# A change to a kernel

A Trainium2 kernel in Tile. Each change is traced through the code before it is run; then its result is given, and at the end why.

## The inputs

From the reference program:

~~~python
kernel_name = 'mk_gnn_preln_d1_gnn_r8_884bc8'
~~~

The reference program's inputs, by name, type and shape:

~~~text
x: float32 [12500, 128]
src: int32 [400000]
dst: int32 [400000]
edge_attr_32: float32 [400000, 32]
edge_weight1: float32 [400000, 1]
node_vec1: float32 [12500, 1]
L0_gnn_w_src: float32 [128, 128]
L0_gnn_b_src: float32 [128]
L0_gnn_w_dst: float32 [128, 128]
L0_gnn_fc_w1: float32 [32, 64]
L0_gnn_fc_b1: float32 [64]
L0_gnn_fc_w2: float32 [64, 64]
L0_gnn_fc_b2: float32 [64]
L0_gnn_fc_w3: float32 [64, 128]
L0_gnn_fc_b3: float32 [128]
L0_gnn_w_sep: float32 [128, 256]
L0_gnn_b_sep: float32 [256]
L0_gnn_alpha_dot: float32 [1, 8, 16]
L0_gnn_w_proj: float32 [128, 128]
L0_gnn_b_proj: float32 [128]
~~~

## The kernel

This version passes the check below. Parts that the changes do not touch are left out, as marked.

~~~python
from contextlib import ExitStack
import numpy as np
import concourse.bass as bass
import concourse.tile as tile
from concourse import mybir
from concourse.bass import ds
from concourse.masks import make_identity
from concourse._compat import with_exitstack
F32 = mybir.dt.float32
BF16 = mybir.dt.bfloat16
I32 = mybir.dt.int32
AF = mybir.ActivationFunctionType
ALU = mybir.AluOpType
AX = mybir.AxisListType
PSUM = bass.MemoryType.PSUM
DRAM = bass.MemoryType.DRAM
P = 128
C = 128
H = 8
RAD = 32
BANK = 512
FC = 64
ROW = C + H
# ... lines 24 to 27 left out
TPI = 125
SORT_T = 25
CH = 4
GRP = 16
T = 128
TS = 4
SEC = T * TS
W = 64
PR = 2 * SEC
MP = 8
MQ = 2 * MP
LAG = 13
@with_exitstack
def gnn_kernel(ctx: ExitStack, tc: tile.TileContext, a: dict, out: bass.AP):
    nc = tc.nc
    x, src, dst = a["x"], a["src"], a["dst"]
    ea, ew = a["edge_attr_32"], a["edge_weight1"]
    N, E = x.shape[0], src.shape[0]
    NB = -(-N // P)
    NT = E // P
    RC = E // RP
# ... lines 49 to 54 stand in the diff
    const = ctx.enter_context(tc.tile_pool(name="const", bufs=1))
    t_src = dram.tile([N, C], F32, name="t_src")
    t_dst = dram.tile([N + W, C], F32, name="t_dst")
    agg = dram.tile([N + W, ROW], F32, name="agg")
    xb = dram.tile([N, C], F32, name="xb")
    win = dram.tile([NS * W, ROW], F32, name="win")
    obs_d = dram.tile([2 * NS, ROW], F32, name="obs_d")
    ends_d = dram.tile([1, 2 * NS + 2], I32, name="ends_d")
    max_d = dram.tile([H, 2 * NS], F32, name="max_d")
    sc_d = [dram.tile([MP // 2, P, SEC], F32, name=f"sc_d{i}") for i in range(2)]
    dstp = dram.tile([E + 2, 1], I32, name="dstp")
    same = dram.tile([1, NX + 1], BF16, name="same")
    src_s = dram.tile([E, 1], I32, name="src_s")
    ew_s = dram.tile([E, 1], F32, name="ew_s")
    ea_s = dram.tile([E, RAD], F32, name="ea_s")
    NF = N // P
    tail = N - NF * P
    assert NB == NF + 1
    XG = 14
    groups = [(t, min(t + XG, NF)) for t in range(0, NF, XG)]
    x_v = x[0:NF * P, :].rearrange("(p t) c -> p t c", t=NF)
    xb_v = xb[0:NF * P, :].rearrange("(p t) c -> p t c", t=NF)
    quads = [(t, min(t + 4, NB)) for t in range(0, NB, 4)]
    Q = len(quads)
    def rows(t):
        return P if t < NF else tail
    def blocks(t0, t1):
        return [(P, t0, min(t1, NF))] * (t0 < NF) + [(tail, NF, NB)] * (t1 > NF)
    ident = const.tile([P, P], F32, name="ident")
    make_identity(nc, ident)
# ... lines 85 to 90 left out
    bad = const.tile([1, 1], I32, name="bad")
# ... lines 92 to 98 left out
    nc.vector.tensor_scalar(part8, part, float(H), None, op0=ALU.mult)
# ... lines 100 to 104 left out
    nc.vector.scalar_tensor_tensor(spread, below, float(H), above, op0=ALU.is_lt, op1=ALU.mult)
    zc = 5
    assert N % RP == 0 and N // RP % zc == 0
    z = const.tile([RP, zc * ROW], F32, name="z")
    nc.gpsimd.memset(z, 0.0)
    base = const.tile([1, 2, NP], I32, name="base")
    def zero(i):
        av = agg[0:N, :].rearrange("(p t) c -> p (t c)", p=RP)
        nc.sync.dma_start(out=av[:, i * zc * ROW:(i + 1) * zc * ROW], in_=z)
        if i == 0:
            nc.sync.dma_start(out=agg[N:N + W, :], in_=z[:W, 0:ROW])
    NZ = N // RP // zc
    def mark():
        with tc.tile_pool(name="mark", bufs=1) as mp:
            cur = mp.tile([RP, RC], I32, name="cur")
            prev = mp.tile([RP, RC], I32, name="prev")
# ... lines 121 to 126 left out
    with tc.tile_pool(name="node", bufs=2) as np_, tc.tile_pool(name="node1", bufs=1) as n1, \
            tc.tile_pool(name="node_ps", bufs=2, space=PSUM) as nps, tc.manual_schedule():
        x_all = n1.tile([P, NB, C], F32, name="x_all")
        w_nodes = n1.tile([P, 2, C], F32, name="w_nodes")
        nc.scalar.dma_start(out=w_nodes[:, 0, :], in_=a["w_src"])
        nc.scalar.dma_start(out=w_nodes[:, 1, :], in_=a["w_dst"])
        for t0, t1 in groups:
            nc.sync.dma_start(out=x_all[:, t0:t1, :], in_=x_v[:, t0:t1, :])
        nc.vector.memset(x_all[:, NF, :], 0.0)
        nc.sync.dma_start(out=x_all[:tail, NF, :], in_=x[NF * P:, :])
        w1b = const.tile([P, P], F32, name="w1b")
        nc.vector.memset(w1b, 0.0)
        w2b = const.tile([P, P], F32, name="w2b")
        w3b = const.tile([P, C], F32, name="w3b")
        b12 = const.tile([P, 2], F32, name="b12")
        CC = E // P
        ones_b = n1.tile([P, 1], BF16, name="ones_b")
        nc.vector.memset(ones_b, 1.0)
        cur = n1.tile([P, CC + 1], I32, name="cur")
# ... lines 146 to 151 stand in the diff
            ("fc_w2", [FC, FC]), ("fc_b2", [FC, 1]), ("fc_w3", [FC, C]), ("fc_b3", [C, 1]), ("w_a", [C, C]),
            ("b_a", [C, 1]), ("w_v", [C, C]), ("w_proj", [C, C]), ("b_proj", [P, C]), ("b_v", [C, 1]))}
        b_n, dot, heads, w1, b1, w2, b2, w3, b3, w_a, b_a, w_v, w_proj, b_out, b_v = wt.values()
        def load_targets():
            nc.sync.dma_start(out=cur[:, 1:CC + 1], in_=dst.rearrange("(p c) -> p c", p=P))
# ... lines 157 to 162 stand in the diff
                    at.tensor, at.offset, [[34 * SEC // 2, h], [SEC, 17], [SEC - 1, 2]]))
                at = dst[h * 17 * SEC:h * 17 * SEC + 1]
                nc.sync.dma_start(out=ends[h:NH, 0:16, :], in_=bass.AP(
                    at.tensor, at.offset, [[1, 1], [SEC, 16], [SEC - 1, 2]]))
                at = dst[(NS - 1) * SEC:(NS - 1) * SEC + 1]
                nc.sync.dma_start(out=ends[h:NH, 16, :], in_=bass.AP(
                    at.tensor, at.offset, [[1, 1], [E - 1 - (NS - 1) * SEC, 2]]))
        def weights_list():
            pairs = []
            for name, t in wt.items():
# ... lines 173 to 175 left out
                elif name == "b_proj":
                    ap = ap.to_broadcast([P, C])
                pairs.append((t, ap))
            for f in range(2):
# ... lines 180 to 182 left out
                s = slice(f * FC, (f + 1) * FC)
# ... lines 184 to 187 left out
        mv = n1.tile([P, NB, 3], F32, name="mv")
        assert NB % 2 == 0
        rstd = n1.tile([P, NB], F32, name="rstd")
        shift = n1.tile([P, NB], F32, name="shift")
        hs, mds = {}, {}
        def stats(t0, t1):
            for t in range(t0, t1, 2):
                nc.vector.bn_stats(mv[:, t:t + 2, :].rearrange("p u v -> p (u v)"),
                                   x_all[:, t:t + 2, :].rearrange("p u c -> p c u"))
        def scales(t0, t1):
            s = slice(t0, t1)
            nc.scalar.activation(rstd[:, s], mv[:, s, 2], AF.Sqrt, bias=eps, scale=1.0 / C)
            nc.vector.reciprocal(rstd[:, s], rstd[:, s])
            nc.vector.scalar_tensor_tensor(shift[:, s], mv[:, s, 1], -1.0, rstd[:, s],
                                           op0=ALU.mult, op1=ALU.mult)
        def norm(i):
            t0, t1 = quads[i]
            hs[i] = np_.tile([P, 4, C], F32, name="h", bufs=4)
            for t in range(t0, t1):
                n = rows(t)
# ... lines 208 to 210 left out
                else:
                    nc.gpsimd.tensor_scalar(hs[i][:n, t - t0, :], x_all[:n, t, :], rstd[:n, t:t + 1],
                                            shift[:n, t:t + 1], op0=ALU.mult, op1=ALU.add)
        def turn(i):
            t0, t1 = quads[i]
            h = hs.pop(i)
            pt = nps.tile([P, 4, P], F32, name="pt")
            for t in range(t0, t1):
                n = rows(t)
                nc.tensor.transpose(pt[:, t - t0, :n], h[:n, t - t0, :], ident[:n, :n])
            w = (t1 - t0 - 1) * P + rows(t1 - 1)
            nc.vector.tensor_scalar(x_all[:, t0:t1, :].rearrange("p u n -> p (u n)")[:, :w],
                                    pt.rearrange("p u n -> p (u n)")[:, :w], 0.0, None, op0=ALU.max)
        def products(i, k):
            t0, t1 = quads[i]
            pm = nps.tile([P, 4, C], F32, name="pm", bufs=4)
            for t in range(t0, t1):
                n = rows(t)
# ... lines 229 to 233 left out
            for n, u0, u1 in blocks(t0, t1):
                nc.scalar.copy(ms[:n, u + u0 - t0:u + u1 - t0, :], pm[:n, u0 - t0:u1 - t0])
            if k and i % 2 == 0 and i + 1 < Q:
                return
            table = (t_src, t_dst)[k]
            tv = table[0:NF * P, :].rearrange("(p t) c -> p t c", t=NF)
            t0 -= u
            f1 = min(t1, NF)
            if t0 < f1:
                nc.sync.dma_start(out=tv[:, t0:f1, :], in_=ms[:, 0:f1 - t0, :])
            if t1 > NF:
                nc.sync.dma_start(out=table[NF * P:N, :], in_=ms[:tail, NF - t0, :])
        idx0 = const.tile([P, P], I32, name="idx0")
        def first():
            ri = n1.tile([P, P], I32, name="ri")
            nc.sync.dma_start(out=ri, in_=src.rearrange("(t p) -> t p", p=P)[0:P, :])
            rows_0 = n1.tile([P, P], F32, name="rows_0")
            nc.vector.tensor_copy(rows_0, ri)
            pt = nps.tile([P, P], F32, name="tot", bufs=1)
            nc.tensor.transpose(pt, rows_0, ident)
            nc.vector.tensor_copy(idx0, pt)
        gt = n1.tile([P, CC], BF16, name="gt")
# ... lines 256 to 258 left out
        def fits():
            cnt = n1.tile([P, 1], F32, name="cnt")
            nc.vector.memset(cnt, 0.0)
            span = n1.tile([NH, 17], F32, name="span")
            nc.vector.tensor_sub(span, ends[:, :, 1], ends[:, :, 0])
            nc.vector.tensor_scalar(span, span, float(W - 1), None, op0=ALU.is_ge)
            nc.vector.tensor_reduce(cnt[:NH, :], span, AX.X, ALU.add)
            tot = nps.tile([1, BANK], F32, name="tot", bufs=1)
            for o in range(0, CC, BANK):
                w = min(BANK, CC - o)
                nc.tensor.matmul(tot[:, :w], ones_b, gt[:, o:o + w], start=(o == 0), stop=False,
                                 skip_group_check=True)
# ... lines 271 to 277 stand in the diff
            nc.vector.memset(none, -1)
            nc.sync.dma_start(out=ends_d[:, 0:1], in_=none[:, 0:1])
            nc.sync.dma_start(out=ends_d[:, 2 * NS + 1:2 * NS + 2], in_=none[:, 1:2])
            nc.sync.dma_start(out=t_dst[N:N + W, :], in_=z[:W, 0:C])
            nc.sync.dma_start(out=eb.rearrange("p s i -> p (s i)"),
                              in_=ends_d[0:1, 1:2 * NS + 1].to_broadcast([P, 2 * NS]))
        NE = 2 * NS
        NC = -(-NE // P)
        ids = const.tile([P, NC], I32, name="ids")
        def places():
            to = n1.tile([NC, 2, P], I32, name="to")
            nc.vector.memset(to, -1)
            for j in range(2):
                nc.sync.dma_start(out=to[0:NC - 1, j, :], in_=ends_d[:, 1 + j:1 + j + (NC - 1) * P]
                                  .rearrange("o (g p) -> (o g) p", p=P))
                nc.sync.dma_start(out=to[NC - 1:NC, j, 0:NE - (NC - 1) * P],
                                  in_=ends_d[:, 1 + j + (NC - 1) * P:1 + j + NE])
            on = n1.tile([NC, P], F32, name="on")
            nc.vector.tensor_tensor(on, to[:, 0, :], to[:, 1, :], op=ALU.is_equal)
            nc.vector.scalar_tensor_tensor(on, on, SKIP, to[:, 0, :], op0=ALU.mult, op1=ALU.add)
            pt = nps.tile([P, NC], F32, name="pb", bufs=1)
            nc.tensor.transpose(pt, on, ident[:NC, :NC])
            nc.vector.tensor_copy(ids, pt)
# ... lines 301 to 303 left out
        tgt = const.tile([P, NP], F32, name="tgt")
        far = const.tile([P, NS], BF16, name="far")
        bare = const.tile([P, ROW], F32, name="bare")
        nc.vector.memset(bare, 0.0)
        def cuts():
            nc.vector.tensor_scalar(w_score, heads, dot, 0.8, op0=ALU.mult, op1=ALU.mult)
            nc.vector.memset(w_s, 0.0)
            nc.vector.tensor_copy(w_s[:, 0:H], w_score[:, 0:C:C // H])
            bvb = n1.tile([C, P], F32, name="bvb")
            nc.vector.tensor_copy(bvb, b_v.to_broadcast([C, P]))
            pv = nps.tile([P, 4, P], F32, name="pt")
            nc.tensor.matmul(pv[:, 0, :], bvb, w_proj, start=True, stop=True)
            nc.vector.tensor_add(b_out, pv[:, 0, :], b_out)
            nc.tensor.transpose(pv[:, 1, :], bvb, ident)
            nc.vector.tensor_scalar(bare[:, 0:C], pv[:, 1, :], -1e-16, None, op0=ALU.mult)
            nc.vector.tensor_copy(z.rearrange("p (t c) -> p t c", c=ROW),
                                  bare[:RP].unsqueeze(1).to_broadcast([RP, zc, ROW]))
# ... lines 321 to 327 left out
            for f in range(2):
                q = slice(f * W, (f + 1) * W)
                nc.vector.tensor_scalar(tgt[q, :], eb[q, f::2, 0], part[q, :], float(f * W),
                                        op0=ALU.add, op1=ALU.subtract)
            places()
            sm = n1.tile([P, CC], BF16, name="sm")
            for j in range(4):
                s_ = slice(j * CC // 4, (j + 1) * CC // 4)
# ... lines 336 to 338 left out
            more = n1.tile([1, NX + 1 - E], BF16, name="more")
            nc.vector.memset(more, RESTART)
            nc.sync.dma_start(out=same[:, E:NX + 1], in_=more)
        for i in range(3):
            stats(*quads[i])
            scales(*quads[i])
            norm(i)
            if i == 0:
                turn(0)
        for i in (3, 4):
            stats(*quads[i])
        scales(quads[3][0], quads[4][1])
        more = iter(weights_list())
        for i in range(Q):
            if i + 1 < Q:
                turn(i + 1)
            if i + 3 < Q:
# ... lines 356 to 359 left out
            if i + 5 < Q:
                stats(*quads[i + 5])
            if i % 2 and i + 4 < Q:
                scales(quads[i + 4][0], quads[min(i + 5, Q - 1)][1])
# ... lines 364 to 367 left out
            if i >= 3:
                for load in (next(more, None), next(more, None)):
# ... lines 370 to 375 left out
        for i in range(Q - 4, Q):
# ... lines 377 to 379 left out
    def edges(src_r, ew_r, ea_t, key):
        dst_r = dstp[1:E + 1, :].rearrange("(t p) o -> t (p o)", p=P)
        nxt_r = dstp[2:E + 2, :].rearrange("(t p) o -> t (p o)", p=P)
        group = f"scatter_{key}"
        with tc.tile_pool(name=f"idx_{key}", bufs=1) as ip, \
                tc.tile_pool(name=f"ld_{key}", bufs=3) as lp, \
                tc.tile_pool(name=f"gt_{key}", bufs=6) as gp, \
                tc.tile_pool(name=f"sb_{key}", bufs=2) as sp, \
                tc.tile_pool(name=f"ps_{key}", bufs=2, space=PSUM) as pp, \
                tc.For_i(0, NT // TPI, 1, name=f"edges_{key}") as it:
            rows = ip.tile([TPI, 4, P], F32, name="rows")
# ... lines 391 to 408 left out
            def loads(g):
                t0, n = g * GRP, min(GRP, TPI - g * GRP)
                e_t = lp.tile([P, GRP, RAD], F32, name="e_t")
# ... lines 412 to 418 left out
            def gather(c):
                t0, n = chunks[c]
                gs = gp.tile([P, CH, C], F32, name="gs")
# ... lines 422 to 429 left out
            def front(c):
                t0, n = chunks[c]
                w = n * P
                e_t, _ = loaded[t0 // GRP]
                gs, gd = gathered.pop(c)
# ... lines 435 to 458 left out
                p3 = pp.tile([C, CH * P], F32, name="mlp")
# ... lines 460 to 464 left out
                pa = pp.tile([C, CH * P], F32, name="msg")
# ... lines 466 to 474 left out
            def scores(c):
# ... lines 476 to 478 left out
                _, s_t = loaded[t0 // GRP]
# ... lines 480 to 483 left out
                if c:
                    last, lw = states[c - 1][0], chunks[c - 1][1] * P
# ... lines 486 to 498 left out
            def sums(c):
# ... lines 500 to 502 left out
                V = pp.tile([C, CH * P], F32, name="sv")
# ... lines 504 to 506 left out
                if c:
                    last, lw = states[c - 1][0], chunks[c - 1][1] * P
# ... lines 509 to 517 left out
            def send(c):
# ... lines 519 to 530 left out
                for j in range(n):
                    st = nc.gpsimd.indirect_dma_start(
# ... lines 533 to 537 left out
            NC = len(chunks)
# ... lines 539 to 562 left out
    def sort():
# ... lines 564 to 567 left out
        T = SORT_T
        with tc.tile_pool(name="so1", bufs=1) as k1, tc.tile_pool(name="so2", bufs=2) as k2, \
                tc.tile_pool(name="so_ps", bufs=1, space=PSUM) as kp:
# ... lines 571 to 582 left out
            def columns(it, more):
# ... lines 584 to 588 left out
                rows = k2.tile([T, 5, P], F32, name="rows")
# ... lines 590 to 623 left out
            low = kp.tile([P, NB], F32, name="pg")
            nc.tensor.matmul(low, above, place, start=True, stop=True)
            nc.vector.tensor_add(place, low, exc)
            with tc.For_i(0, NT // T, 1, name="place") as it:
# ... lines 628 to 630 left out
                e_t = k2.tile([P, T, RAD], F32, name="e_t")
                nc.sync.dma_start(out=e_t, in_=ea_t[:, ds(it * T, T), :])
                for t in range(T):
                    lo, hi = digits(cols, t)
                    lp = kp.tile([P, P], F32, name="lp")
# ... lines 636 to 662 left out
    def windows():
# ... lines 664 to 668 left out
        with tc.tile_pool(name="ps", bufs=1, space=PSUM) as pp, \
                tc.manual_schedule(), ExitStack() as held, ExitStack() as work:
            lp = held.enter_context(tc.tile_pool(name="ld", bufs=2, side="right"))
            sp = work.enter_context(tc.tile_pool(name="wk2", bufs=2))
# ... lines 673 to 675 left out
            eTs, h1s, h2s, ohT, m3, mr, mTs, als, S_all, sms, Ps, Pem, pvx, ohs, accs, xs, Ms, pms, p3s, rads, rel, locs, made = (
# ... lines 677 to 693 left out
            def prep_make(u):
                ri, rb = made[u]
                rows = lp.tile([P, P], F32, name="rows", bufs=1)
# ... lines 697 to 702 left out
            def prep_turn(u):
                rows = made.pop(u)
                pt = half
# ... lines 706 to 714 left out
                e_g[k] = lp.tile([T, 2, TS * RAD], F32, name="e_t", bufs=4)
# ... lines 716 to 757 left out
            def gather(k, f):
                gs = lp.tile([P, TS, C], F32, name=f"gs{f}", bufs=3)
# ... lines 760 to 769 left out
                pe = pp.tile([P, 2, T], F32, name="m1")
# ... lines 771 to 775 left out
                p1 = [pp.tile([P, 2 * T], F32, name="m1"), half[:, 0:2 * T]]
# ... lines 777 to 785 left out
                p2 = pp.tile([P, 2, BANK], F32, name="p3")
# ... lines 787 to 802 left out
                p3s[k] = pp.tile([C, 2, BANK], F32, name="p3")
# ... lines 804 to 806 left out
            def radial(k):
                p3 = p3s.pop(k)
# ... lines 809 to 814 left out
            def sources(k, f):
                pms[k, f] = pp.tile([C, SEC], F32, name=f"pm{f}")
                gs = gath.pop((k, f))
# ... lines 818 to 833 left out
            def alphas(k, f):
                pa = pp.tile([C, SEC], F32, name="pa")
# ... lines 836 to 839 left out
                return pa[:, 0:n], sl[:, 0:n]
            def alphas_sum(k, f, pa, sl):
                al = sp.tile([C, SEC], F32, name="al", bufs=6)[:, 0:tiles(k, f) * T]
                nc.vector.scalar_tensor_tensor(al, pa, 0.25, sl, op0=ALU.mult, op1=ALU.add)
                als[2 * k + f] = al
            def scores(k):
                ps = pp.tile([P, SEC], F32, name="m1")
                js = range(4 if has(k) else 2)
                ns = [tiles(k - 1 + j // 2, j % 2) * T for j in js]
                for j in js:
                    nc.tensor.matmul(ps[32 * j:32 * j + 32, 0:ns[j]], w_s, als.pop(2 * k - 2 + j),
# ... lines 851 to 853 left out
                if m == LAST_M:
                    if b == 0:
                        S_all[m] = sp.tile([P, SEC], F32, name="S")
                        nc.vector.memset(S_all[m], 0.0)
                    for j0 in range(0, len(ns), 2):
                        for n0, n1, j1 in ((0, ns[j0 + 1], j0 + 2), (ns[j0 + 1], ns[j0], j0 + 1)):
                            if n0 < n1:
                                q = slice(32 * j0, 32 * j1)
                                nc.scalar.activation(Sp[q, n0:n1], ps[q, n0:n1], AF.Identity, bias=b_s[q], scale=1.0)
                    for j in js:
                        q = 32 * b + H * j
                        nc.sync.dma_start(out=S_all[m][q:q + H, 0:ns[j]], in_=Sp[32 * j:32 * j + H, 0:ns[j]])
# ... lines 866 to 868 left out
                if b == MP // 2 - 1:
                    S_all[m] = sp.tile([P, SEC], F32, name="S")
                    at = sc_d[m % 2][0]
                    at = bass.AP(at.tensor, at.offset, [[32 * SEC, MQ], [SEC, H], [1, SEC]])
# ... lines 873 to 877 left out
            def spread_marks(m, o):
                pt = pp.tile([P, SEC], F32, name="m1")
                nc.tensor.matmul(pt, spread, sms[m][:, o:o + SEC], start=True, stop=True)
                return pt
            def softmax_up(m):
                Ms[m] = sp.tile([P, 2, SEC], F32, name="M")
                nc.vector.tensor_tensor_scan(Ms[m][:, 0, :], spread_marks(m, 0), S_all[m], RESTART,
                                             op0=ALU.add, op1=ALU.max)
            def softmax_down(m):
                M = Ms[m]
                nc.vector.tensor_tensor_scan(M[:, 1, ::-1], spread_marks(m, 1)[:, ::-1], M[:, 0, ::-1], RESTART,
                                             op0=ALU.add, op1=ALU.max)
            def softmax_exp(m):
# ... lines 891 to 894 left out
                with nc.allow_non_contiguous_dma(reason="the maxima at the sections' ends"):
                    n = min(MQ, NS - m * MQ)
                    whole = MQ if n == MQ else n - 1
                    for e, q0, q1, o in ((0, 0, n, 0), (1, 0, whole, SEC - 1),
                                         (1, whole, n, E - 1 - (NS - 1) * SEC)):
                        if q1 > q0:
                            at = max_d[0:1, (m * MQ + q0) * 2 + e:(m * MQ + q0) * 2 + e + 1]
                            at = bass.AP(at.tensor, at.offset, [[2, q1 - q0], [2 * NS, H], [1, 1]])
                            nc.sync.dma_start(out=at, in_=M[q0 * H:q1 * H, 1, o:o + 1])
            def softmax_T(m, i):
                pt = half[:T, :].rearrange("p (t q) -> p t q", t=TS // 2)
                t0 = i * (TS // 2)
                for t in range(TS // 2):
                    nc.tensor.transpose(pt[:, t, :], Ps[m][:, (t0 + t) * T:(t0 + t + 1) * T], ident)
                if i == 0:
                    Pem[m] = sp.tile([T, TS, MQ, H], F32, name="Pem")
                nc.scalar.copy(Pem[m][:, t0:t0 + TS // 2].rearrange("p t q h -> p t (q h)"), pt)
            def weights(c):
                pvx[c] = sp.tile([T, 2, TS, ROW], F32, name="pvx", bufs=3)
                q = c % MP * 2
                for f in range(2):
                    nc.scalar.copy(pvx[c][:, f, :, C:ROW], Pem[c // MP][:, :, q + f, :])
            def one_hot(c):
                loc = locs[c // 16]
                ohs[c] = sp.tile([T, 8, W], F32, name="oh", bufs=2)
                t0 = c % 16 * 8
                nc.vector.tensor_tensor(
                    ohs[c][:, :, 0:W - 1], lane[:T, 0:W - 1].unsqueeze(1).to_broadcast([T, 8, W - 1]),
                    loc[:, t0:t0 + 8].unsqueeze(2).to_broadcast([T, 8, W - 1]), op=ALU.is_equal)
                nc.vector.tensor_tensor(
                    ohs[c][:, :, W - 1].rearrange("p (f t) -> p f t", f=2),
                    loc[:, t0:t0 + 8].rearrange("p (f t) -> p f t", f=2),
                    far[:T, 2 * c:2 * c + 2].unsqueeze(2).to_broadcast([T, 2, TS]), op=ALU.is_equal)
            def values(c, f):
                V = pp.tile([T, TS, C], F32, name="V") if c < NP - LAG else \
                    pp.tile([T, TS, C], F32, name=f"pm{f}")
                n = tiles(c, f)
                for t in range(n):
                    o = f * SEC + t * T
                    nc.tensor.matmul(V[:, t, :], mTs[c][:, o:o + T], w_v, start=True, stop=True)
                q = c % MP * 2 + f
                nc.vector.tensor_mul(
                    pvx[c][:, f, 0:n, 0:C].rearrange("p t (h k) -> p t h k", h=H),
                    V[:, 0:n, :].rearrange("p t (h k) -> p t h k", h=H),
                    Pem[c // MP][:, 0:n, q, :].unsqueeze(3).to_broadcast([T, n, H, C // H]))
            def sums(c):
                acc = half[:, 0:ROW]
                for t in range(TS):
                    for f in range(2):
                        n = tiles(c, f)
                        if t < n:
                            nc.tensor.matmul(acc[f * W:(f + 1) * W, :], ohs[c][:, f * TS + t, :],
                                             pvx[c][:, f, t, :], start=(t == 0), stop=(t == n - 1),
                                             skip_group_check=True)
                ob = sp.tile([P, ROW], F32, name="ob", bufs=3)
                nc.vector.tensor_add(ob, acc, bare)
# ... lines 951 to 961 stand in the diff
                    o = quads[i][0]
                    nc.sync.dma_start(out=xs[i][:n, t0 - o:t1 - o, :],
                                      in_=x_v[:, t0:t1, :] if n == P else x[NF * P:N, :].unsqueeze(1))
            def add_x(i):
                t = xs.pop(i)
                for n, t0, t1 in blocks(*quads[i]):
                    u = t[:n, t0 - quads[i][0]:t1 - quads[i][0], :]
                    for j in range(t1 - t0):
                        nc.vector.tensor_add(u[:, j, :], u[:, j, :], b_out[:n])
                    nc.sync.dma_start(out=xb_v[:, t0:t1, :] if n == P else xb[NF * P:N, :].unsqueeze(1), in_=u)
            LAST_M = (NP - 1) // MP
            rows_w = win.rearrange("(s w) c -> s w c", w=W)
            nodes, differ, cuts, mxs, ups, des, rrs, tots = ({} for _ in range(8))
            SB = P // 4
            LATE = SB + LAG + 2
            def width(g):
                return min(P, NE - g * P)
            def small():
                return half.rearrange("p (k q) -> p k q", k=2)
            def block_load(g):
                w, e0 = width(g), g * P
                nodes[g] = sp.tile([P, P + 2], I32, name="node", bufs=1)
                nc.sync.dma_start(out=nodes[g][:, 0:w + 2], in_=ends_d[0:1, e0:e0 + w + 2].to_broadcast([P, w + 2]))
                mxs[g] = sp.tile([P, P], F32, name="mx", bufs=2)
                at = max_d[0:1, e0:e0 + 1]
                nc.sync.dma_start(out=mxs[g][:, 0:w], in_=bass.AP(
                    at.tensor, at.offset, [[NE, H], [0, C // H], [1, w]]))
            def block_rows(g):
                q = width(g) // 2
                s = g * (P // 2)
                rrs[g] = sp.tile([P, ROW], F32, name="rr", bufs=1)
                for i in range(2):
                    nc.sync.dma_start(out=rrs[g][i * q:(i + 1) * q, :], in_=rows_w[s:s + q, i * (W - 1), :])
            def block_maxima(g):
                w, node = width(g), nodes.pop(g)
# ... lines 997 to 1005 left out
                nc.vector.tensor_tensor_scan(ups[g][:, 1:1 + w], cuts[g][:, 0:w], mxs[g][:, 0:w],
                                             ups[g][:, 0:1] if g else RESTART, op0=ALU.add, op1=ALU.max)
            def block_factors(g):
                w, up, mx = width(g), ups[g], mxs[g][:, 0:width(g)]
                de = des[g] = sp.tile([P, P], F32, name="de", bufs=2)[:, 0:w]
                nc.vector.tensor_add(de, up[:, 0:w], cuts.pop(g)[:, 0:w])
# ... lines 1012 to 1015 left out
                nc.vector.tensor_mul(mx[:, 1:w:2], mx[:, 1:w:2], differ.pop(g)[:, 1:w:2])
            def block_columns(g):
                w, rr = width(g), rrs.pop(g)
                rx = sp.tile([P, C], F32, name="rx", bufs=1)
                nc.scalar.copy(rx[:w].rearrange("p (h k) -> p h k", h=H),
                               rr[:w, C:ROW].unsqueeze(2).to_broadcast([w, H, C // H]))
                pt = small()
                nc.tensor.transpose(pt[:, 0, 0:w], rr[:w, 0:C], ident[:w, :w])
                nc.tensor.transpose(pt[:, 1, 0:w], rx[:w, :], ident[:w, :w])
                mx = mxs.pop(g)
                tots[g] = [sp.tile([P, P], F32, name=n, bufs=2) for n in ("rn", "rd")]
                for k, r in enumerate(tots[g]):
                    nc.vector.tensor_mul(r[:, 0:w].rearrange("p (s i) -> p i s", i=2),
                                         pt[:, k, 0:w].rearrange("p (i s) -> p i s", i=2),
                                         mx[:, 0:w].rearrange("p (s i) -> p i s", i=2))
            def block_totals(g):
                w, de = width(g), des.pop(g)
                for k, r in enumerate(tots[g]):
                    nc.vector.tensor_tensor_scan(r[:, 0:w], de, r[:, 0:w],
                                                 tots[g - 1][k][:, P - 1:P] if g else 0.0, op0=ALU.mult, op1=ALU.add)
            def block_rows_out(g, ob):
                w = width(g)
                po = small().rearrange("p k q -> p (k q)")
                nc.tensor.transpose(po[:w, 0:C], tots[g][0][:, 0:w], ident)
                nc.tensor.matmul(po[:w, C:ROW], tots[g][1][:, 0:w], ident[:, 0:P:P // H], start=True, stop=True)
                nc.scalar.copy(ob[:w, :], po[:w, 0:ROW])
            def block_out(g):
                ob = sp.tile([P, ROW], F32, name="obk", bufs=1)
                block_rows_out(g, ob)
                nc.sync.dma_start(out=obs_d[g * P:(g + 1) * P, :], in_=ob)
            def scatter(g):
                w = width(g)
                st = nc.gpsimd.indirect_dma_start(
                    out=agg[0:N, :], in_=comb[g][:w, :], in_offset=None,
                    out_offset=bass.IndirectOffsetOnAxis(ap=ids[:w, g:g + 1], axis=0),
# ... lines 1051 to 1060 stand in the diff
            def has(k):
                return 0 <= k < NP
            prep[0] = idx0
            for k in range(2):
                load_e(k)
            def step(k):
                c = k - LAG
                if has(c - 2) and k <= NP:
                    store_win(c - 2)
# ... lines 1070 to 1082 left out
                if has(c - 2) and k <= NP:
# ... lines 1084 to 1094 left out
                if 0 <= i < Q and q == 0:
                    load_x(i)
                if 0 <= i < Q and q == 7:
                    add_x(i)
                if k % 16 == LAG - 1 and has(k - LAG + 1):
# ... lines 1100 to 1103 left out
                if k >= NP:
                    m, r = LAST_M + 1, k - NP + 1
# ... lines 1106 to 1118 left out
                if has(k + 1):
                    split_md(k + 1, 2)
                if has(k + 2):
                    mlp1(k + 2)
                if has(k):
                    mlp3(k)
                if has(k + 1):
                    one_hot_T(k + 1)
                if has(k):
# ... lines 1128 to 1134 stand in the diff
                if has(c):
                    one_hot(c)
                if 0 <= k - 2 < NP - 1 and k % 2 == 1:
                    scores(k - 2)
                if k == NP:
                    alphas_sum(k - 1, 1, *alphas(k - 1, 1))
                    scores(k)
                if has(c):
                    values(c, 1)
                if has(k - MP) and r == 4:
                    softmax_T(m - 1, 0)
                if has(k - 1) and k < NP:
# ... lines 1147 to 1157 left out
                if has(k - 1) and k < NP:
# ... lines 1159 to 1162 left out
                    mlp2(k + 1)
                if has(k - MP) and r == 4:
                    softmax_T(m - 1, 1)
                if has(k - MP):
                    if r == 2:
                        softmax_up(m - 1)
                    elif r == 3:
                        softmax_down(m - 1)
                        softmax_exp(m - 1)
# ... lines 1172 to 1187 stand in the diff
                2: lambda: block_factors(last - 1),
                5: lambda: block_load(last),
                6: lambda: block_maxima(last),
                7: lambda: (block_factors(last), block_rows(last - 1)),
# ... lines 1192 to 1197 stand in the diff
                step(k)
# ... lines 1199 to 1281 stand in the diff
    with fit.Else():
        for i in range(NZ):
            zero(i)
        with tc.tile_pool(name="none", bufs=1) as op:
            none = op.tile([1, 1], I32, name="none")
            nc.vector.memset(none, -1)
            nc.sync.dma_start(out=dstp[0:1, :], in_=none)
            nc.sync.dma_start(out=dstp[E + 1:E + 2, :], in_=none)
        with tc.tile_pool(name="bias", bufs=1) as op:
            bias = op.tile([RP, C], F32, name="bias")
            nc.sync.dma_start(out=bias, in_=a["b_src"].to_broadcast([RP, C]))
            td = op.tile([RP, N // RP, C], F32, name="td")
            tv = t_dst[0:N, :].rearrange("(p t) c -> p t c", p=RP)
            nc.sync.dma_start(out=td, in_=tv)
            nc.vector.tensor_tensor(td, td, bias.unsqueeze(1).to_broadcast([RP, N // RP, C]), op=ALU.add)
            nc.sync.dma_start(out=tv, in_=td)
            xt = op.tile([RP, N // RP, C], F32, name="xt")
            nc.sync.dma_start(out=xt, in_=x.rearrange("(p t) c -> p t c", p=RP))
            nc.vector.tensor_tensor(xt, xt, b_out[:RP].unsqueeze(1).to_broadcast([RP, N // RP, C]), op=ALU.add)
            nc.sync.dma_start(out=xb.rearrange("(p t) c -> p t c", p=RP), in_=xt)
        sort()
# ... lines 1303 to 1315 stand in the diff
    def rows(v):
        return np.ascontiguousarray(v)
    g = {k.removeprefix("L0_gnn_"): np.asarray(v) for k, v in inputs.items()}
    w_sep = g["w_sep"].reshape(C, H, 2, C // H)
    b_sep = g["b_sep"].reshape(H, 2, C // H)
    head = np.arange(C) // (C // H)
    given = {
        "x": g["x"], "src": g["src"], "dst": g["dst"],
# ... lines 1324 to 1332 left out
        "w_proj": g["w_proj"], "b_proj": g["b_proj"].reshape(1, C),
# ... lines 1334 to 1336 left out
    for name, v in given.items():
        arrays[f"in_{name}"] = rows(v)
# ... lines 1339 to 1343 left out
~~~

## The check

Each version is built for the chip and then run in the instruction-level simulator with its race detector on. The run must end, and the outputs must be finite and agree with the reference within bounds. A version can fail by a data race, a semaphore race, a deadlock, NaN or inf, wrong values, a read of memory that it has not written, or a refusal by the build. The simulator fills memory that was never written with NaN and refuses most reads of bytes that still belong to an earlier tile. Tile gives a tile its slot at its first write; tiles of one tag take their slots in the order in which the code first writes them, while other ready work may be reordered; a deadlock over slots is found when the kernel is built.

## Change 1, to the kernel above

~~~diff
--- before.py
+++ after.py
@@ -49,6 +49,9 @@
     NS = -(-E // SEC)
     NP = NS // 2
     NX = -(-NP // MP) * MP * PR
+    NU = 25
+    EARLY_1, EARLY = 20, 23
+    EARLY_S = [(-(-2 * NS // P) - i) * (P // 2) for i in (2, 1)]
     assert NT * P == E and RC * RP == E and NT % TPI == 0 and NT % SORT_T == 0
     assert NB <= P and N < SKIP and E % T == 0 and NS % 34 == 0 and NP % 2 == 1
     dram = ctx.enter_context(tc.tile_pool(name="dram", bufs=1, space=DRAM))
@@ -146,6 +149,7 @@
         nc.vector.memset(cur[0:1, 0:1], -1)
         NH = NS // 17
         ends = n1.tile([NH, 17, 2], I32, name="ends")
+        lim = n1.tile([1, 2], I32, name="lim")
         eb = n1.tile([P, NS, 2], I32, name="eb")
         wt = {name: const.tile(shape, F32, name="c_" + name) for name, shape in (
             ("b_src", [C, 1]), ("dot", [C, 1]), ("heads", [C, C]), ("fc_w1", [RAD, FC]), ("fc_b1", [FC, 1]),
@@ -157,6 +161,8 @@
             at = dst[CC - 1:CC]
             with nc.allow_non_contiguous_dma(reason="single targets"):
                 nc.sync.dma_start(out=cur[1:P, 0:1], in_=bass.AP(at.tensor, at.offset, [[CC, P - 1], [1, 1]]))
+                for i, s in enumerate(EARLY_S):
+                    nc.sync.dma_start(out=lim[:, i:i + 1], in_=dst[s * SEC:s * SEC + 1].unsqueeze(1))
                 at = dst[0:1]
                 h = NH - 1
                 nc.sync.dma_start(out=ends[0:h], in_=bass.AP(
@@ -271,7 +277,11 @@
             nc.tensor.matmul(tot[:, 0:1], cnt, ones[:, 0:1], start=False, stop=True, skip_group_check=True)
             sum_ = n1.tile([1, 1], F32, name="sum_")
             nc.vector.tensor_reduce(sum_, tot, AX.X, ALU.add)
-            nc.vector.tensor_copy(bad, sum_)
+            low = n1.tile([1, 2], F32, name="low")
+            for i, u in enumerate((EARLY_1, EARLY)):
+                nc.vector.tensor_scalar(low[:, i:i + 1], lim[:, i:i + 1], float(u * (N // NU)), None, op0=ALU.is_lt)
+            nc.vector.tensor_add(sum_, low[:, 0:1], sum_)
+            nc.vector.tensor_add(bad, low[:, 1:2], sum_)
             nc.sync.dma_start(out=ends_d[:, 1:2 * NS + 1].rearrange("o (p c) -> (o p) c", p=NH),
                               in_=ends.rearrange("p s i -> p (s i)"))
             none = n1.tile([1, 2], I32, name="none")
@@ -951,11 +961,21 @@
                 accs[c] = ob
             def store_win(c):
                 nc.sync.dma_start(out=win[c * P:(c + 1) * P, :], in_=accs[c])
+            def order(ins, s):
+                i = 1 if s < EARLY_S[0] else 2 if s < EARLY_S[1] else 3
+                for j in (1, 2):
+                    if j < i:
+                        tc.declare_no_dep(ins, group=f"early_{j}", reason="its rows follow those of the earlier sections")
+                    if i <= j:
+                        tc.declare_no_dep(ins, group=f"later_{j}", reason="its rows precede those of the later sections")
+                if i < 3:
+                    tc.add_to_no_dep_group(f"early_{i}", ins)
+                if i > 1:
+                    tc.add_to_no_dep_group(f"later_{i - 1}", ins)
             def store(c, f):
                 at = nc.sync.value_load(base[0:1, f, c:c + 1])
                 st = nc.sync.dma_start(out=agg[ds(at, W - 1), :], in_=accs[c][f * W:(f + 1) * W - 1, :])
-                if 2 * c + 1 >= (NC - 1) * (P // 2):
-                    tc.declare_no_dep(st.ins, group="combined", reason="its rows follow those of the blocks")
+                order(st.ins, 2 * c)
             def load_x(i):
                 xs[i] = lp.tile([P, 4, C], F32, name="xs", bufs=1)
                 for n, t0, t1 in blocks(*quads[i]):
@@ -1051,10 +1071,8 @@
                     bounds_check=N - 1, oob_is_err=False)
                 tc.declare_no_dep(st.ins, group="combined", reason="each node's row is written once")
                 tc.add_to_no_dep_group("combined", st.ins)
+                order(st.ins, g * (P // 2))
             comb = {}
-            def combined(g):
-                comb[g] = tail_pool.tile([P, ROW], F32, name="comb", bufs=2)
-                return comb[g]
             stages = {0: lambda g: (block_load(g), block_rows(g)), 2: block_maxima, 4: block_factors,
                       5: block_columns, 6: block_totals, 8: block_out}
             assert LAST_M * MP == (NC - 1) * SB and NP - LAST_M * MP < MP and LATE + (NC - 3) * SB + 8 < NP
@@ -1128,7 +1146,9 @@
                     radial(k)
                 if has(c - 1):
                     sums(c - 1)
-                    if k >= NP:
+                    if k == NP + LAG:
+                        last_rows_2()
+                    elif k >= NP:
                         store_win(c - 1)
                         store(c - 1, 0)
                         store(c - 1, 1)
@@ -1172,16 +1192,41 @@
                 j, o = divmod(k - LATE, SB)
                 if 0 <= j < NC - 2 and o in stages:
                     stages[o](j)
+            def bring(j):
+                g0, g1 = 3 * j, min(3 * j + 3, NC - 2)
+                t = lp.tile([P, 3, ROW], F32, name="e_t", bufs=4)
+                nc.sync.dma_start(out=t[:, 0:g1 - g0, :],
+                                  in_=obs_d[g0 * P:g1 * P, :].rearrange("(g p) c -> p g c", p=P))
+                for g in range(g0, g1):
+                    comb[g] = t[:, g - g0, :]
+            assert NC - 2 <= 12
             for k in range(-5, NP):
                 step(k)
+                if 0 <= k - (NP - 6) < 4:
+                    bring(k - (NP - 6))
+                if k == NP - 3:
+                    for g in range(NC - 2):
+                        scatter(g)
             held.close()
-            tail_pool = held.enter_context(tc.tile_pool(name="fin1", bufs=1, side="right"))
-            x_fin = tail_pool.tile([P, NB, C], F32, name="x_fin")
-            x_loads = load_xb(x_fin)
+            fin = held.enter_context(tc.tile_pool(name="fin", bufs=2, side="right"))
             last = NC - 1
+            un = Units(fin, 8, 9, lambda u: pp.tile([P, 4, P], F32, name=("V", "pa")[u % 2]),
+                       lambda u: pp.tile([P, 4, C], F32, name=("p3", "m1")[u % 2]))
             def out_rows(g):
-                block_rows_out(g, combined(g))
+                comb[g] = fin.tile([P, ROW], F32, name="comb")
+                block_rows_out(g, comb[g])
                 scatter(g)
+            def last_rows():
+                q, s = width(last) // 2, last * (P // 2)
+                rrs[last] = sp.tile([P, ROW], F32, name="rr", bufs=1)
+                for i in range(2):
+                    nc.sync.dma_start(out=rrs[last][i * q:(i + 1) * q - 2, :],
+                                      in_=rows_w[s:s + q - 2, i * (W - 1), :])
+            def last_rows_2():
+                q = width(last) // 2
+                for i in range(2):
+                    nc.sync.dma_start(out=rrs[last][(i + 1) * q - 2:(i + 1) * q, :],
+                                      in_=accs[NP - 1][i * (W - 1):i * (W - 1) + W + 1:W, :])
             jobs = {
                 0: lambda: block_load(last - 1),
                 1: lambda: block_maxima(last - 1),
@@ -1192,6 +1237,7 @@
                 8: lambda: block_columns(last - 1),
                 9: lambda: block_totals(last - 1),
                 10: lambda: out_rows(last - 1),
+                11: last_rows,
             }
             assert SB * (NC - 1) + LAG + 1 == NP + 7
             for k in range(NP, NP + LAG + 1):
@@ -1199,83 +1245,83 @@
                 j = k - NP
                 if j in jobs:
                     jobs[j]()
-                if 0 <= j - 2 < NC - 2:
-                    nc.sync.dma_start(out=combined(j - 2), in_=obs_d[(j - 2) * P:(j - 1) * P, :])
-                    scatter(j - 2)
-                if j >= 3:
-                    next(x_loads, None)
-            for _ in x_loads:
-                pass
-            block_rows(last)
+                if j == 0:
+                    un.load_x(0, 3)
+                    for u in range(7):
+                        un.load_g(u)
+                if j == 1:
+                    un.quotients(0)
+                    un.quotients(1)
+                    un.turn(0)
+                if j >= 2:
+                    un.run(1 + j % 2, EARLY)
+            un.run(1, EARLY)
             block_columns(last)
+            un.run(1, EARLY)
             block_totals(last)
             out_rows(last)
+            un.run(NU, EARLY)
             work.close()
-            with tc.tile_pool(name="fin", bufs=3) as fp:
-                final(fp, x_fin, lambda i: pp.tile([P, 4, P], F32, name=("pm0", "pm1", "V")[i % 3]),
-                      lambda i: pp.tile([P, 4, C], F32, name=("p3", "pa", "m1")[i % 3]))
-    XQ = 12
-    out_v = out[0:NF * P, :].rearrange("(p t) c -> p t c", t=NF)
-    agg_v = agg[0:NF * P, :].rearrange("(p t) c -> p t c", t=NF)
-    def load_xb(x_fin):
-        for t0, t1 in groups:
-            nc.scalar.dma_start(out=x_fin[:, t0:t1, :], in_=xb_v[:, t0:t1, :])
-            yield
-        nc.scalar.dma_start(out=x_fin[:tail, NF, :], in_=xb[NF * P:N, :])
-        yield
-    def final(fp, x_fin, turned, product):
-        starts = list(range(0, NB, XQ))
-        gs, qs, qTs = {}, {}, {}
-        def load_g(i):
-            gs[i] = fp.tile([P, XQ, ROW], F32, name="g", bufs=len(starts))
-            for n, t0, t1 in blocks(starts[i], min(starts[i] + XQ, NB)):
-                o = starts[i]
-                nc.sync.dma_start(out=gs[i][:n, t0 - o:t1 - o, :],
-                                  in_=agg_v[:, t0:t1, :] if n == P else agg[NF * P:N, :].unsqueeze(1))
-        def quotients(i):
-            r = fp.tile([P, XQ, H], F32, name="r")
-            qs[i] = fp.tile([P, XQ, C], F32, name="q")
-            g = gs.pop(i)
-            for n, t0, t1 in blocks(starts[i], min(starts[i] + XQ, NB)):
-                s = slice(t0 - starts[i], t1 - starts[i])
-                m = t1 - t0
-                nc.vector.tensor_scalar(r[:n, s, :], g[:n, s, C:ROW], 1e-16, None, op0=ALU.add)
-                nc.vector.reciprocal(r[:n, s, :], r[:n, s, :])
-                nc.vector.tensor_mul(
-                    qs[i][:n, s, :].rearrange("p t (h k) -> p (t h) k", h=H),
-                    g[:n, s, 0:C].rearrange("p t (h k) -> p t h k", h=H),
-                    r[:n, s, :].unsqueeze(3).to_broadcast([n, m, H, C // H]))
-        def turn(i):
-            t0, t1 = quads[i]
-            q, o = qs[t0 // XQ], t0 // XQ * XQ
-            pt = turned(i)
-            for t in range(t0, t1):
-                n = rows(t)
-                nc.tensor.transpose(pt[:, t - t0, :n], q[:n, t - o, :], ident[:n, :n])
-            w = (t1 - t0 - 1) * P + rows(t1 - 1)
-            qTs[i] = fp.tile([P, 4, P], F32, name="qT")
-            nc.scalar.copy(qTs[i].rearrange("p u n -> p (u n)")[:, :w], pt.rearrange("p u n -> p (u n)")[:, :w])
-        def finish(i):
-            t0, t1 = quads[i]
-            qT = qTs.pop(i)
-            py = product(i)
-            for t in range(t0, t1):
-                n = rows(t)
-                nc.tensor.matmul(py[:n, t - t0, :], qT[:, t - t0, :n], w_proj, start=True, stop=True)
-            for n, u0, u1 in blocks(t0, t1):
-                y = x_fin[:n, u0:u1, :]
-                nc.vector.tensor_add(y, py[:n, u0 - t0:u1 - t0, :], y)
-                nc.sync.dma_start(out=out_v[:, u0:u1, :] if n == P else out[NF * P:N, :].unsqueeze(1), in_=y)
-        for i in range(len(starts)):
-            load_g(i)
-        quotients(0)
-        turn(0)
-        for i in range(Q):
-            if i % 3 == 1 and i // 3 + 1 < len(starts):
-                quotients(i // 3 + 1)
-            if i + 1 < Q:
-                turn(i + 1)
-            finish(i)
+            un.run(NU, NU)
+    UP, UT = 125, 4
+    UN = UP * UT
+    assert N % UN == 0 and NU == N // UN
+    class Units:
+        def __init__(self, pool, nx, ng, turned, product):
+            self.pool, self.nx, self.ng, self.turned, self.product = pool, nx, ng, turned, product
+            self.x, self.g, self.qT = {}, {}, {}
+            self.nq = self.nt = self.nf = self.ng_ = 0
+        def view(self, t, u):
+            return t[u * UN:(u + 1) * UN, :].rearrange("(p t) c -> p t c", t=UT)
+        def load_x(self, u0, u1):
+            for u in range(u0, min(u1, NU)):
+                self.x[u] = self.pool.tile([UP, UT, C], F32, name="xu", bufs=self.nx)
+                nc.sync.dma_start(out=self.x[u], in_=self.view(xb, u))
+        def load_g(self, u):
+            self.g[u] = self.pool.tile([UP, UT, ROW], F32, name="g", bufs=self.ng)
+            eng = nc.scalar if u < EARLY else nc.sync
+            self.ng_ = u + 1
+            ld = eng.dma_start(out=self.g[u], in_=self.view(agg, u))
+            if u < EARLY_1:
+                tc.declare_no_dep(ld.ins, group="later_1", reason="their nodes follow those of the early units")
+            if u < EARLY:
+                tc.declare_no_dep(ld.ins, group="later_2", reason="their nodes follow those of the early units")
+                tc.add_to_no_dep_group("early_1" if u < EARLY_1 else "early_2", ld.ins)
+        def quotients(self, u):
+            g = self.g[u]
+            r = self.pool.tile([UP, UT, H], F32, name="r")
+            nc.vector.tensor_scalar(r, g[:, :, C:ROW], 1e-16, None, op0=ALU.add)
+            nc.vector.reciprocal(r, r)
+            q = g[:, :, 0:C].rearrange("p t (h k) -> p t h k", h=H)
+            nc.vector.tensor_mul(q, q, r.unsqueeze(3).to_broadcast([UP, UT, H, C // H]))
+            self.nq = u + 1
+        def turn(self, u):
+            g, pt = self.g.pop(u), self.turned(u)
+            for t in range(UT):
+                nc.tensor.transpose(pt[:, t, :UP], g[:, t, 0:C], ident[:UP, :UP])
+            self.qT[u] = self.pool.tile([P, UT, UP], F32, name="qT")
+            nc.scalar.copy(self.qT[u], pt[:, :, :UP])
+            self.nt = u + 1
+        def finish(self, u):
+            qT, py, y = self.qT.pop(u), self.product(u), self.x.pop(u)
+            for t in range(UT):
+                nc.tensor.matmul(py[:UP, t, :], qT[:, t, :], w_proj, start=True, stop=True)
+            nc.vector.tensor_add(y, py[:UP], y)
+            nc.sync.dma_start(out=self.view(out, u), in_=y)
+            self.nf = u + 1
+        def run(self, n, end):
+            for _ in range(n):
+                if self.nf >= end:
+                    return
+                u = self.nf
+                while self.ng_ < min(u + 8, end):
+                    self.load_g(self.ng_)
+                while self.nq < min(u + 3, end):
+                    self.quotients(self.nq)
+                while self.nt < min(u + 2, end):
+                    self.turn(self.nt)
+                self.finish(u)
+                self.load_x(u + 3, u + 4)
     unfit = nc.values_load(bad[0:1, 0:1], min_val=0, max_val=2 * E)
     with tc.If(unfit == 0) as fit:
         windows()
@@ -1303,13 +1349,12 @@
         mark()
         edges(src_s.rearrange("(t p) o -> t (p o)", p=P), ew_s.rearrange("(t p) o -> t (p o)", p=P),
               ea_s.rearrange("(t p) c -> p t c", p=P), "b")
-        with tc.tile_pool(name="fin_b", bufs=3) as fp, tc.tile_pool(name="fin1_b", bufs=1) as f1, \
-                tc.tile_pool(name="fin_ps", bufs=2, space=PSUM) as fps, tc.manual_schedule():
-            x_fin = f1.tile([P, NB, C], F32, name="x_fin")
-            for _ in load_xb(x_fin):
-                pass
-            final(fp, x_fin, lambda i: fps.tile([P, 4, P], F32, name="pt"),
-                  lambda i: fps.tile([P, 4, C], F32, name="py"))
+        with tc.tile_pool(name="fin_b", bufs=3) as fp, tc.tile_pool(name="fin_ps", bufs=2, space=PSUM) as fps, \
+                tc.manual_schedule():
+            un = Units(fp, 10, 10, lambda u: fps.tile([P, 4, P], F32, name="pt"),
+                       lambda u: fps.tile([P, 4, C], F32, name="py"))
+            un.load_x(0, 3)
+            un.run(NU, NU)
 def kernel(**inputs):
     import concourse.bacc as _bacc
     from concourse.bass_utils import run_bass_kernel_spmd as _run
~~~

### Trace

1. The hunks, in order.
 - Constants `NU`, `EARLY_1`, `EARLY`, `EARLY_S`.
 - New tile `lim` `[1, 2]` and two one-element loads from `dst`.
 - `bad` gains two threshold tests through `low`.
 - New `order`, called by `store` and `scatter`, with groups `early_1/2` and `later_1/2`. The old "combined" declaration leaves `store`.
 - `combined` is removed.
 - `step` calls `last_rows_2()` at `k == NP + LAG` in place of the final `store_win` and two `store` calls.
 - `bring` puts block rows into tag `e_t`. The scatters of the early blocks move to `k == NP - 3`.
 - Pool `fin` replaces `fin1`. `last_rows` and `last_rows_2` replace `block_rows(last)`. `jobs` gains entry 11.
 - `Units` replaces `final` and `load_xb` in both branches, and reuses the PSUM tags `V`, `pa`, `p3`, `m1`.

2. Sizes. `NU == N // 500` and `N % UN == 0` give N = 12500, so NB = 98. E must be a multiple of 16000, and NS = ceil(E/512) must be a multiple of 34 with NS/2 odd. E = 400000 gives NS = 782 = 34·23 and NP = 391. Then NE = 1564, NC = 13, the last width is 1564 − 1536 = 28, SB = 32 and LAST_M = 48. The printed asserts agree: 384 + 14 = 398 = NP + 7, and 47 + 320 + 8 = 375 < 391. `EARLY_S` is [704, 768].

3. Can the threshold test reject the normal input? `lim` holds `dst[360448]` and `dst[393216]`. If the targets are spread evenly, about 32 edges per node puts these near 11264 and 12288, above 10000 and 11500. `lim` is loaded before `low` reads it, and both columns of `low` are written. The sum stays below `2 * E`. The fast branch is the expected one.

4. Do the early unit loads see final rows? Units below 20 cover nodes below 10000, and sections from 704 on begin above that. Runs at j = 2..9 finish 1+2+1+2+1+2+1+2 = 12 units, so loads reach unit 18. At j = 10 `out_rows(last - 1)` is traced before `un.run`, which loads unit 19. Units 20 to 22 therefore come after the scatter of block 11, and they do not exempt `later_1`. Blocks 0 to 10 scatter at NP − 3. These orders hold.

5. Do the stores keep their order across section 704? `store` writes 63 rows from the section's base, while a section spans about 16 nodes, so section 703's rows overlap those of 704. `order` puts pair 351's stores in `early_1`, and pair 352 declares no dependency on `early_1`. The ring `ob` has `bufs=3`: writing `accs[352]` waits for the stores of 349, not for those of 351. Both stores are on `nc.sync`, and the Trainium skill's DMA page says that two DMAs on one queue are not ordered in their writes. Pair 384 meets the same at `early_2`. Some other wait on the sync queue in the omitted lines could order them, so this stays a possible race.

6. `bring` is called for j = 0..3 at k = 385..388. Blocks 0..10 split as 3, 3, 3, 2. The last `block_out` is at 47 + 320 + 8 = 375, so every row of `obs_d` that is read exists. A slot of `e_t` grows from 256 floats to 408 per partition, about 2.4 KiB over four slots. The scatters of all eleven blocks follow at 388. The `load_e` calls inside `step` are not printed, so slot pressure there cannot be settled, though `load_e(0)` and `load_e(1)` precede k = −5 and suggest a long lead.

7. Units' operands. `turn` transposes `[125, 128]` into `pt[:, t, :125]`, and `finish` multiplies K = 128 by 125 columns. Each output slice is 128 fp32 and four of them fill one 2 KiB bank. `nx = 8` holds few live `x` tiles. `ng = 9` holds units u to u + 7, eight tiles. VectorE and ScalarE read PSUM legally, with one PSUM input in `tensor_add`.

8. `last_rows_2` takes partitions `i * 63 : i * 63 + 65 : 64`, which is 0 and 64 for i = 0, then 63 and 127 for i = 1. Those are the first and last window rows of the two halves of pair 390. The destination rows are 12:14 and 26:28. `accs[390]` was just written by `sums(c - 1)` at k = 404, where c − 1 = 390. This half is in order.

9. Who has written what `last_rows` reads? It uses q = 14 and s = 768, and copies `rows_w[s:s + q - 2, ...]`, sections 768 to 779. These are pairs 384 to 389, since section 778 is the first half of pair 389 and 779 the second. `win` for a pair is written only by `store_win`.

10. Times of `store_win` in the tail, with `c = k - LAG`:
 - k = 391 (j = 0): c − 1 = 377. The other path stores c − 2 = 376.
 - k = 398 (j = 7): c − 1 = 384.
 - k = 402 (j = 11): c − 1 = 388.
 - k = 403 (j = 12): c − 1 = 389.
 - k = 404 (j = 13): `last_rows_2()` instead.
 
 In the tail loop `step(k)` precedes `jobs[j]()`, and `jobs` has `11: last_rows`. When entry 11 runs, pairs up to 388 are in `win`, but pair 389 is stored one iteration later.

11. Could a dependency make that read wait for the later store? Dependencies follow traced accesses, and the store of 389 is traced after the read. It can only be made to wait for the read, not the reverse. Could an earlier write cover these bytes? `win` is a DRAM tile, each pair has its own 128 rows, and no printed line initialises them. The removed `block_rows(last)` stood after the whole loop, when all pairs were stored. Thus rows 10, 11, 24 and 25 of `rrs[last]` come from bytes never written, on every schedule.

12. Consequence: `block_columns(last)` transposes these rows and `block_totals(last)` scans them into the rows that `scatter(12)` writes.

13. Weighing. The read of pair 389's window at j = 11 is certain. The unordered stores at sections 704 and 768 are a possible race, dependent on unseen waits. The forecast is a read of unwritten DRAM, with NaN as its visible form and a race as the second candidate.

Verdict before the run: it reads memory that it has not written, or goes out of bounds (chance of passing: 4 in 100).

### Result

The version failed with a data race.

~~~text
RaceCondition: Single-core race (core 0)
WRITE(agg_62) without proper synchronization with prior op WRITE(agg_62) that updates DMAHW5_49 to 7136, but this WRITE only waited on DMAHW5_49 >= 7120. Both are SDMA packets (numbered per (queue, engine) ring, over the whole run, in the order their producers registered them): prior is packets on HWDGE queue of SP (qSPDynamicHW) engines 0,1,2,3,4,5,6,7,8 (#3191 on engine 0); current is packets on HWDGE queue of SP (qSPDynamicHW) engines 0,1,2,3,4,5,6,7,8 (#3193 on engine 0): the two DMAs spray these bytes over their engines differently (or the simulator does not know which engine moves which  [cut]
Prior Instruction I-54091 :  SP DMACopy wait:S[DMAHW0_49]>=7136 out=[dt.float32@agg_62_set:R[SP_tmp_87139][[136, 63], [1, 136]], R64[SP_bcreg1_lo:SP_bcreg1_hi]] in=[dt.float32@ob_54009_set+8704:[[136, 63], [1, 136]], R64[SP_bcreg1_lo:SP_bcreg1_hi]] queue=qSPDynamicHW mode=Copy oob_is_err=True cce_op=AluOpType.bypass single_packet=False ant_dge_precooked=True  update:S[DMAHW5_49]+=16
Current Instruction I-54214 :  SP DMACopy wait:S[DMAHW7_49]>=7120 out=[dt.float32@agg_62_set:R[SP_tmp_87143][[136, 63], [1, 136]], R64[SP_bcreg1_lo:SP_bcreg1_hi]] in=[dt.float32@ob_54152_set:[[136, 63], [1, 136]], R64[SP_bcreg1_lo:SP_bcreg1_hi]] queue=qSPDynamicHW mode=Copy oob_is_err=True cce_op=AluOpType.bypass single_packet=False ant_dge_precooked=True  update:S[DMAHW7_49]+=16
~~~

## Trying a fix

Step 5 names it: `ob_54009` at +8704 (half 1) updates `DMAHW5_49` to 7136; the next pair's `ob_54152` saw only 7120. Stores must leave the early groups. Also mended: step 9's pair-389 read, and pair 390's two `store` calls, which the `elif` drops.

~~~diff
--- before.py
+++ after.py
@@ -962,5 +962,5 @@
             def store_win(c):
                 nc.sync.dma_start(out=win[c * P:(c + 1) * P, :], in_=accs[c])
-            def order(ins, s):
+            def order(ins, s, block=False):
                 i = 1 if s < EARLY_S[0] else 2 if s < EARLY_S[1] else 3
                 for j in (1, 2):
@@ -969,5 +969,5 @@
                     if i <= j:
                         tc.declare_no_dep(ins, group=f"later_{j}", reason="its rows precede those of the later sections")
-                if i < 3:
+                if block and i < 3:
                     tc.add_to_no_dep_group(f"early_{i}", ins)
                 if i > 1:
@@ -1072,5 +1072,5 @@
                 tc.declare_no_dep(st.ins, group="combined", reason="each node's row is written once")
                 tc.add_to_no_dep_group("combined", st.ins)
-                order(st.ins, g * (P // 2))
+                order(st.ins, g * (P // 2), True)
             comb = {}
             stages = {0: lambda g: (block_load(g), block_rows(g)), 2: block_maxima, 4: block_factors,
@@ -1151,4 +1151,5 @@
                     elif k >= NP:
                         store_win(c - 1)
+                    if k >= NP:
                         store(c - 1, 0)
                         store(c - 1, 1)
@@ -1238,5 +1239,5 @@
                 9: lambda: block_totals(last - 1),
                 10: lambda: out_rows(last - 1),
-                11: last_rows,
+                12: last_rows,
             }
             assert SB * (NC - 1) + LAG + 1 == NP + 7
~~~

Early groups now hold only unit loads and scatters, so stores and scatters keep their order after earlier stores, at 704 and 768 alike. At j = 12 pair 389 is in `win`; pair 390 reaches `agg`. No tile is added. The main risk is a dependency on early scatters lost behind exempt stores, or slots of `e_t` in unprinted lines. Chance of passing: 73 in 100.

The patched version passed the check.

The run bears out that the stores' membership of the early groups was the fault: with stores kept out, the race is gone, though the patched version was not run on a chip. The patch cures the fault and gives up only the declared independence of later stores and scatters from early stores; unit loads keep their exemptions. Entry 12 and pair 390's restored `store` calls follow from the printed lines, but no run shows that either was needed. The printed lines show no further place of this kind; the lines left out are not judged.

## Why change 1 failed

The Trainium skill's page on DMA decides it: a queue does not order two writes, and only a full completion semaphore does. Before the change the stores joined no group. Those from pair 384 on declared independence from "combined", which held only scatters, so stores kept their mutual waits. A chip would be harmed: if the older write lands last, `bare` rows replace real sums.

The trace in hindsight. Step 5 found the pair, the group and the skill's rule, then called it "a possible race" because a wait in omitted lines "could order them". That assumed a rescue without evidence: `declare_no_dep` removes the edge for this pair, and the `ob` ring that the step had itself checked reaches back only to 349. Step 13 then called the race "dependent on unseen waits" and ranked the read of `win` first. Time order was not weighed: with `c = k - LAG`, the stores at 352 and 384 come before j = 11, so the race is met first.

Steps 9 to 11 stand on recount, but the failing run stopped at the race, so the effect of that read was not seen. The patched version does not have it: entry `12: last_rows` follows `step(403)`. Step 1 listed the loss of the last two `store` calls, and no later step asked what it does to `agg`.

To carry over. When a change both adds a DMA write to a no-dependency group and lets later writes ignore that group, compare the full row range of each member with that of every later write that ignores the group, and treat an overlap, on one queue or on several, as a race unless a remaining wait orders the two.
